# A change to a kernel

A Trainium2 kernel in raw Bass. Each change is traced through the code before it is run; then its result is given, and at the end why.

## The inputs

The reference program's inputs, by name, type and shape:

~~~text
L0_attn_x: float32 [4, 1024, 256]
L0_attn_Wq: float32 [256, 256]
L0_attn_Wk: float32 [256, 256]
L0_attn_Wv: float32 [256, 256]
L0_attn_Wo: float32 [256, 256]
L0_attn_quadrant_weights: float32 [4]
L0_ffn_fast_b: float32 [16, 16]
L0_ffn_w_fc: float32 [1024, 256]
L0_ffn_w_proj: float32 [256, 1024]
L0_ffn_u: float32 [1024, 16]
L0_ffn_v: float32 [16, 256]
L0_ffn_gate: float32 []
L1_attn_A: float32 [256, 16, 16]
L1_attn_Bm: float32 [256, 16]
L1_attn_Cm: float32 [256, 16]
L1_attn_Dm: float32 [256]
L1_attn_ln_w: float32 [256]
L1_attn_ln_b: float32 [256]
L1_attn_W_out: float32 [256, 256]
L1_attn_b_out: float32 [256]
L1_ffn_Wg: float32 [256, 16]
L1_ffn_bg: float32 [16]
L1_ffn_bias: float32 [16]
L1_ffn_W1: float32 [16, 256, 512]
L1_ffn_b1: float32 [16, 512]
L1_ffn_W2: float32 [16, 512, 256]
L1_ffn_b2: float32 [16, 256]
~~~

## The kernel

This version passes the check below. Parts that the changes do not touch are left out, as marked.

~~~python
from collections import namedtuple
from contextlib import ExitStack
import concourse.bass as bass
from concourse import mybir
F32 = mybir.dt.float32
BF16 = mybir.dt.bfloat16
F32R = mybir.dt.float32r
I32 = mybir.dt.int32
U32 = mybir.dt.uint32
ALU = mybir.AluOpType
ACT = mybir.ActivationFunctionType
AX = mybir.AxisListType.X
ds = bass.ds
P = 128
BATCH, SEQ, D = 4, 1024, 256
# ... lines 16 to 21 left out
BANK = 512
EPS = 1e-5
H, HD = 16, 16
HH = HD // 2
HG = 4
UNITS = BATCH * H // HG
UPB = H // HG
KT = SEQ // P
QT = SEQ // P
QC = SEQ // BANK
PARTS = 2
PAIR_Q = [0, 1, 0]
PAIR_K = [0, 0, 1]
KROWS = len(PAIR_Q) * HD
AROWS = KROWS + PARTS
HALF = P // 2
HR = HG // 2
RING = 3
PIECES = 8
E = 16
# ... lines 42 to 93 left out
more = lambda c, k: not isinstance(c, int) or c + k < NC
# ... lines 95 to 103 left out
def transformer_kernel(nc, ins, out):
# ... lines 105 to 125 left out
    with outer:
        ps = outer.enter_context(nc.psum_tensor("ps", [P, 8, BANK], F32))
# ... lines 128 to 131 left out
        inverses = nc.dram_tensor("softmax_inverses", [UNITS // 2, 2 * HG, SEQ], F32, kind="Internal").ap()
# ... lines 133 to 135 left out
        with mid:
            ffw = FeedForwardWeights(sbuf, mid)
            with ExitStack() as st:
# ... lines 139 to 142 left out
                packed = sbuf(st, "packed_sums", [P, 2, 2 * HG * SEQ // P])
                def invert_sums(dve, pair):
                    dve.wait_ge(heads_moved, 16 * 2 * HG * 2 * (pair + 1))
                    nc.vector.reciprocal(packed[:, pair % 2], packed[:, pair % 2]).then_inc(inverted, 1)
                def spread_inverses(sp, pair):
# ... lines 148 to 153 left out
                    sp.dma_start(sums[:], bass.AP(tensor=line.tensor, offset=line.offset, ap=[[SEQ, 2 * HG], [0, HD], [1, SEQ]])).then_inc(sums_spread, 16)
# ... lines 155 to 160 left out
                KQ = [sbuf(st, f"KQ{r}", [P, 2, HR, SEQ], F32R) for r in range(2)]
                queries = lambda r: KQ[r][:, 1].rearrange("p h n -> p (h n)").rearrange("p (b h n) -> p b h n", b=QC, n=BANK)
# ... lines 163 to 165 left out
                def load_qk(sp, u, r, some=range(QK_LOADS)):
                    b, g = u // UPB, u % UPB
                    src = pqk.rearrange("s a k p t -> s a (k p) t").rearrange("s a (g h c) t -> s a g c h t", h=HG, c=HD)
                    for n in some:
                        j, y = n // 2 % len(PAIR_Q), n % 2
                        row = HALF * y + HD * j
                        if n < K_LOADS:
                            to, side, part, start, width = KQ[r][row:row + HD, 0], 1, PAIR_K[j], 0, SEQ
                        else:
                            qc = n // K_LOADS - 1
                            to, side, part, start, width = queries(r)[row:row + HD, qc], 0, PAIR_Q[j], BANK * qc, BANK
                        sp.dma_start(to.bitcast(F32),
                                     src[side, part, ds(g, 1), :, HR * y:HR * (y + 1), ds(SEQ * b + start, width)].rearrange("g c h t -> (g c) h t")).then_inc(kq_loaded[r], 16)
                with ExitStack() as s1:
                    W = sbuf(s1, "w_raw", [P, 3, DK, D])
# ... lines 181 to 205 left out
                with ExitStack() as s2:
# ... lines 207 to 210 left out
                    def banks_free(eng, n):
                        if n < 3 * DK:
                            eng.wait_ge(lo_ready, 2 * DK * NC + n)
                        else:
                            eng.wait_ge(v_kept, NC + 1)
                    att = attention(nc, sem, s2, sbuf, ps, KQ, queries, kq_loaded, load_qk, V, slot, sums, maxima, packed, heads_moved, weighed,
                                    invert_sums, spread_inverses, weigh_heads, ffw, projected, parts_stored, banks_free)
                    with nc.Block() as block:
# ... lines 219 to 240 left out
                        def _(pool):
# ... lines 242 to 251 left out
                            def set_ones(r):
                                pool.wait_ge(norm.rooted, r + 3)
                                for y in range(2):
                                    nc.gpsimd.memset(KQ[r][HALF * y + 32:HALF * (y + 1), 0].rearrange("p h n -> p (h n)").bitcast(F32), 1.0).then_inc(ones_set, 1)
# ... lines 256 to 264 left out
                        def _(dve):
# ... lines 266 to 283 left out
                            half = W[:, Wk].rearrange("p k (h a c) -> p k h a c", h=H, a=2)
# ... lines 285 to 288 left out
                            for a in range(2):
                                for k in range(DK):
                                    nc.vector.scalar_tensor_tensor(half[:, k, :, a, :], wk[:, k, :, 0, :], quad[:, 2 * a:2 * a + 1],
# ... lines 292 to 393 left out
class AttentionMaxima:
    def __init__(self, sbuf, stack):
        QH = QT // QC
        self.mx = sbuf(stack, "mx", [P, RING, HG * QT])
        self.nmp = sbuf(stack, "nmp", [P, QC, 2, PARTS, HR * QH])
# ... lines 399 to 450 left out
def output_projection(nc, sem, sbuf, ps, X, slot, weighed, invert_sums, spread_inverses, weigh_heads, ident, ffw):
    wfT, wpT, pscale, wf, wp, u, fb, v, gate, sc = ffw.wfT, ffw.wpT, ffw.pscale, ffw.wf, ffw.wp, ffw.u, ffw.fb, ffw.v, ffw.gate, ffw.sc
    with ExitStack() as s0:
# ... lines 454 to 460 left out
        two = lambda bank: ps[:, bank:bank + 2].rearrange("p a n -> p (a n)")
# ... lines 462 to 464 left out
        with nc.Block() as block:
# ... lines 466 to 472 left out
            def _(act):
# ... lines 474 to 478 left out
                for half, bank in enumerate((6, 2)):
                    act.wait_ge(t_done, half + 1)
                    nc.scalar.copy(flat(wpT[:])[:, half * FH:(half + 1) * FH], two(bank)).then_inc(t_hi, 1)
                for half, bank in enumerate((0, 4)):
                    act.wait_ge(t_done, half + 3)
                    nc.scalar.copy(wfT[0][:, half], two(bank)).then_inc(t_hi, 1)
# ... lines 485 to 487 left out
            def _(dve):
# ... lines 489 to 499 left out
                for half, bank in enumerate((0, 4)):
                    dve.wait_ge(t_hi, half + 3)
                    nc.vector.tensor_tensor(wfT[1][:, half], two(bank), wfT[0][:, half].bitcast(F32), op=ALU.subtract).then_inc(t_lo, 1)
            @block.tensor
            def _(pe):
# ... lines 505 to 527 left out
                for half, bank in enumerate((6, 2)):
                    if bank == 2:
                        pe.wait_ge(o_added, NC)
                    for k in range(FK):
                        kk, o = divmod(k + half * FK, DK)
                        last = nc.tensor.transpose(ps[:, bank + k // 4, (k % 4) * P:(k % 4 + 1) * P], wp[:, o, kk * P:(kk + 1) * P], ident[:])
                    last.then_inc(t_done, 1)
                for half, bank in enumerate((0, 4)):
                    if bank == 4:
                        pe.wait_ge(f_rows, FK)
                    for k in range(FK):
                        last = nc.tensor.transpose(ps[:, bank + k // 4, (k % 4) * P:(k % 4 + 1) * P], wf[:, k, half * P:(half + 1) * P], ident[:])
# ... lines 540 to 559 left out
        two = lambda bank: ps[:, bank:bank + 2].rearrange("p a n -> p (a n)")
# ... lines 561 to 705 left out
def ssm(nc, sem, sbuf, ps, X, ident, ssi, bm_in, cm_in, dm_in, lnw_in, lnb_in, wout_in, bout_in, by_k):
# ... lines 707 to 709 left out
    W = GC * NT
# ... lines 711 to 1187 left out
def moe(nc, sem, sbuf, ps, X, ident, out_tiles, wg_in, bg_in, bias_in, w1_in, b1_in, w2_in, b2_in):
# ... lines 1189 to 1191 left out
    with ExitStack() as st:
# ... lines 1193 to 1441 left out
        with ExitStack() as s1:
# ... lines 1443 to 1457 left out
            of_tile = lambda eng, k: eng.value_load(owner[0:1, ds(k, 1)] if not isinstance(k, int) else owner[0:1, k:k + 1], min_val=0, max_val=E - 1)
# ... lines 1459 to 1467 left out
            with nc.Block() as block:
# ... lines 1469 to 1490 left out
                def _(act):
                    def body(k, r):
# ... lines 1493 to 1495 left out
                        if not is_first(k):
                            half(k - 1, 1 - z)
                        if not (isinstance(k, int) and k == MT - 1):
                            first_weights(k + 1, 1 - z)
                    def first_weights(k, z):
                        e = of_tile(act, k)
                        nc.scalar.copy(w1[:, z].rearrange("p k h -> p (k h)"), W1[:, ds(e, 1)].rearrange("p a k h -> p (a k h)")).then_inc(w1_kept, 1)
                    def half(k, z):
                        e = of_tile(act, k)
                        act.wait_ge(ht_done, k + 1)
                        for j in range(HK):
                            nc.scalar.activation(hT[:, z, j], ps[:, HA_BANK[z], j * P:(j + 1) * P], ACT.Relu, bias=b1T[:, ds(EK * e + j, 1)]).then_inc(hta_kept, 1)
# ... lines 1508 to 1510 left out
                    half(MT - 1, (MT - 1) % 2)
                @block.vector
                def _(dve):
                    def outputs(k, r):
                        z = r % 2
                        e = of_tile(dve, k)
# ... lines 1517 to 1520 left out
                    def body(k, r):
                        z = r % 2
                        e = of_tile(dve, k)
# ... lines 1524 to 1533 left out
                def _(pe):
# ... lines 1535 to 1540 left out
                    def second(k, z):
                        e = of_tile(pe, k)
# ... lines 1543 to 1613 left out
def attention(nc, sem, stack, sbuf, ps, KQ, queries, kq_loaded, load_qk, V, slot, sums, maxima, packed, heads_moved, weighed, invert_sums, spread_inverses, weigh_heads, ffw, projected, parts_stored, banks_free):
    kept = sums
    VO = sbuf(stack, "VO", [P, 2, KT, HG, 2 * HD])
    KQ.append(sbuf(stack, f"KQ{RING - 1}", [P, 2, HR, SEQ], F32R))
    PR = sbuf(stack, "PR", [P, 2, HG, BANK])
    OT = sbuf(stack, "OT", [P, SEQ])
    mx, nmp, nmT = maxima.mx, maxima.nmp, maxima.nmT
    SLOTS, PAIRS = 3, 2
    MAX_BANK, ST_BANK, OT_BANK = 0, 2 * PAIRS, 2 * PAIRS + SLOTS
# ... lines 1623 to 1628 left out
    STEPS = QC * KT
    BLOCKS, MAXES = STEPS * HG, HG * QT
    ROWS = 2 * (P // 32)
    MOVES = 2 * HG
    order = [(HR * y + x, q) for q in range(QT) for x in range(HR) for y in (1, 0)]
    LOADS = (2 + 2 * QC) * len(PAIR_Q)
    QH = QT // QC
    AHEAD = HG * QH
# ... lines 1637 to 1639 left out
    PART = BANK // WPARTS
    max_bank = lambda u, t: MAX_BANK + 2 * ((MAXES * u + t) % PAIRS)
    st_bank = lambda u, s: ST_BANK + (BLOCKS * u + s) % SLOTS
    half = lambda h, n: slice(HALF * (h // HR), HALF * (h // HR) + n)
    of_tile = lambda kq, h, q: kq[half(h, KROWS), q // QH, h % HR, q % QH * P:(q % QH + 1) * P]
    def vector(dve):
        def reduce(u, t):
            h, q = order[t]
            b = max_bank(u, t)
            dve.wait_ge(max_done, MAXES * u + t + 1)
# ... lines 1650 to 1655 left out
        for u in range(UNITS):
            for t in range(MAXES):
# ... lines 1658 to 1660 left out
                groups, past = divmod(MAXES * u + t + 1, AHEAD)
# ... lines 1662 to 1664 left out
    def scalar(act):
        def keep_heads(u, qc, part):
# ... lines 1667 to 1669 left out
            nc.scalar.copy(OT[:, qc * BANK + part * PART:qc * BANK + (part + 1) * PART],
# ... lines 1671 to 1674 left out
        for u in range(UNITS):
            for s in range(BLOCKS):
                step, h = s // HG, s % HG
# ... lines 1678 to 1689 left out
    def gpsimd(pool):
# ... lines 1691 to 1694 left out
        for y in range(2):
            nc.gpsimd.memset(KQ[RING - 1][HALF * y + 32:HALF * (y + 1), 0].rearrange("p h n -> p (h n)").bitcast(F32), 1.0).then_inc(ones_ready, 1)
        pool.wait_ge(ones_ready, 2)
        def negated_rows(u, qc):
# ... lines 1699 to 1701 left out
            pool.wait_ge(red_done, MAXES * u + AHEAD * (qc + 1))
# ... lines 1703 to 1705 left out
            pool.wait_ge(nm_hi, n)
            nc.gpsimd.tensor_tensor(lo.bitcast(F32R), found, hi, op=ALU.subtract).then_inc(nm_lo, 1)
        def values(u):
            if u > 0:
                pool.wait_ge(vo_ready, KT * u)
            if u > 1:
                pool.wait_ge(pv_done, WPARTS * STEPS * (u - 1))
            b, g = u // UPB, u % UPB
            for kt in range(KT):
                nc.gpsimd.tensor_copy(VO[:, u % 2, kt, :, 0:HD],
                                      V[:, KT * (b + 1) + kt, HG * HD * g:HG * HD * (g + 1)].rearrange("p (h c) -> p h c", h=HG)).then_inc(vo_ready, 1)
        for u in range(2):
            values(u)
        for u in range(UNITS):
            for qc in range(QC):
                negated_rows(u, qc)
                if u < 2:
                    ffw.quantise(nc, pool, kept, QC * u + qc)
            if 0 < u < UNITS - 1:
                values(u + 1)
            if u > 2 and u % 2 == 1:
                pool.wait_ge(vo_ready, KT * min(u + 2, UNITS))
                weigh_heads(pool, (u - 3) // 2)
                pool.wait_ge(weighed, PIECES * ((u - 1) // 2))
    def sync(sp):
        def rows(u, qc):
            sp.wait_ge(nm_turned, QC * u + qc + 1)
            for g in range(P // 32):
                for y in range(2):
                    row, of = HALF * y + KROWS, 32 * g + 16 * y
                    src = nmT[of:of + PARTS * HR * QH, qc]
                    dst = queries(u % RING)[row:row + PARTS, qc].rearrange("a h (q n) -> a (h q) n", n=P)[:, :, 32 * g:32 * (g + 1)]
                    sp.dma_start(dst.bitcast(F32), src).then_inc(row_loaded[u % RING], 16)
        def heads(u):
            sp.wait_ge(ot_kept, WPARTS * QC * (u + 1))
            b, g = u // UPB, u % UPB
            pair = u // 2
            for h in range(HG):
                to = HALF * (g % 2) + HD * h
                one = 2 * HD * h + HD
                sp.dma_start(slot(b)[to:to + HD, g // 2], OT[2 * HD * h:2 * HD * h + HD, :]).then_inc(heads_moved, 16)
                sp.dma_start(packed[to:to + HD, pair % 2], OT[one:one + 1, :].rearrange("a (r n) -> a r n", r=HD)).then_inc(heads_moved, 16)
        projected(sp)
        ffw.load(sp)
        for h in range(2):
            parts_stored(sp, h)
        rows(0, 0)
        for u in range(UNITS):
            if u == 0:
                sp.wait_ge(ones_ready, 2)
            if u > 0:
                heads(u - 1)
            for some in (range(LOADS // 2), range(LOADS // 2, LOADS)):
                if u + 2 < UNITS:
                    sp.wait_ge(st_done, BLOCKS * u)
                    load_qk(sp, u + 2, (u + 2) % RING, some)
                if some.start == 0:
                    rows(u, 1)
            if u + 1 < UNITS:
                rows(u + 1, 0)
            if u == 2:
                sp.wait_ge(ffw.steps, ffw.quantised)
            if u > 0 and u % 2 == 0:
                spread_inverses(sp, u // 2 - 1)
        heads(UNITS - 1)
    def first_pass(pe, u, t, k):
        h, q = order[t]
        if k == 0:
            if t == 0:
                pe.wait_ge(kq_loaded[u % RING], 16 * LOADS * (u // RING + 1))
            if MAXES * u + t >= PAIRS:
                pe.wait_ge(red_done, MAXES * u + t - PAIRS + 1)
        kq = KQ[u % RING]
        made = nc.tensor.matmul(ps[:, max_bank(u, t) + k], of_tile(queries(u % RING), h, q),
                                kq[half(h, KROWS), 0, h % HR, k * BANK:(k + 1) * BANK], start=True, stop=True)
        if k == QC - 1:
            made.then_inc(max_done, 1)
    def first_maximum(pe, t):
        if t > 0:
            banks_free(pe, 2 * t)
# ... lines 1786 to 1791 stand in the diff
            if k == 0:
                pe.wait_ge(red_done, min(ahead - PAIRS + 1, MAXES * UNITS))
            nc.tensor.matmul(ps[:, MAX_BANK + 2 * (ahead % PAIRS) + k], of_tile(queries((UNITS - 1) % RING), h, q),
                             kq[half(h, KROWS), 0, h % HR, k * BANK:(k + 1) * BANK], start=True, stop=True)
        def weigh(u, step, part):
            kt = step % KT
            if part == 0:
                pe.wait_ge(exp_done, BLOCKS * u + HG * (step + 1))
                if step < KT:
                    pe.wait_ge(vo_ready, KT * u + kt + 1)
            kept_before = WPARTS * (QC * u + step // KT)
            if kt == 0 and part == 0 and kept_before > 0:
                pe.wait_ge(ot_kept, kept_before)
            if kt == KT - 1 and part > 0:
                pe.wait_ge(ot_kept, kept_before + part)
            cols = slice(part * PART, (part + 1) * PART)
            for h in range(HG):
# ... lines 1809 to 1818 stand in the diff
            for s in range(BLOCKS):
                step, h = s // HG, s % HG
                kt, qc = step % KT, step // KT
                if kt == 0 and h == 0:
                    pe.wait_ge(row_loaded[u % RING], 16 * ROWS * (QC * (u // RING) + qc + 1))
                if BLOCKS * u + s >= SLOTS:
                    pe.wait_ge(exp_done, BLOCKS * u + s - SLOTS + 1)
                nc.tensor.matmul(ps[:, st_bank(u, s)], kq[half(h, AROWS), 0, h % HR, kt * P:(kt + 1) * P],
                                 queries(u % RING)[half(h, AROWS), qc, h % HR], start=True, stop=True).then_inc(st_done, 1)
                t, k = divmod(s, QC)
                ahead = MAXES * u + AHEAD + t + LEAD
                if ahead < MAXES * UNITS:
                    first_pass(pe, ahead // MAXES, ahead % MAXES, k)
                else:
                    again(ahead, k)
                if h % (HG // WPARTS) == HG // WPARTS - 1 and STEPS * u + step > 0:
                    weigh(u if step > 0 else u - 1, (step - 1) % STEPS, h // (HG // WPARTS))
        for part in range(WPARTS):
            weigh(UNITS - 1, STEPS - 1, part)
    return EnginePrograms(vector, scalar, gpsimd, sync, tensor, first_maximum)
_INS = ['L0_attn_x', 'L0_attn_Wq', 'L0_attn_Wk', 'L0_attn_Wv', 'L0_attn_Wo', 'L0_attn_quadrant_weights',
        'L0_ffn_fast_b', 'L0_ffn_w_fc', 'L0_ffn_w_proj', 'L0_ffn_u', 'L0_ffn_v', 'L0_ffn_gate',
        'L1_attn_A', 'L1_attn_Bm', 'L1_attn_Cm', 'L1_attn_Dm', 'L1_attn_ln_w', 'L1_attn_ln_b', 'L1_attn_W_out', 'L1_attn_b_out',
        'L1_ffn_Wg', 'L1_ffn_bg', 'L1_ffn_bias', 'L1_ffn_W1', 'L1_ffn_b1', 'L1_ffn_W2', 'L1_ffn_b2']
def kernel(**inputs):
    import numpy as np
    import concourse.bacc as bacc
    from concourse.bass_utils import run_bass_kernel_spmd
    nc = bacc.Bacc("TRN2", target_bir_lowering=False, num_devices=1)
    nc.disable_value_cache = True
    arrays, args = {}, []
    for name in _INS:
        a = np.ascontiguousarray(inputs[name])
        if a.ndim == 0:
            a = a.reshape(1)
        arrays[f"in_{name}"] = a
        args.append(nc.dram_tensor(f"in_{name}", a.shape, mybir.dt.from_np(a.dtype), kind="ExternalInput").ap())
    out = nc.dram_tensor("out", (BATCH, SEQ, D), F32, kind="ExternalOutput").ap()
    transformer_kernel(nc, args, out)
    r = run_bass_kernel_spmd(nc, [arrays], core_ids=[0])
    return r.results[0]["out"]
~~~

## The check

Each version is built for the chip and then run in the instruction-level simulator with its race detector on. The run must end, and the outputs must be finite and agree with the reference within bounds. A version can fail by a data race, a semaphore race, a deadlock, NaN or inf, wrong values, a read of memory that it has not written, or a refusal by the build. The simulator fills memory that was never written with NaN and refuses most reads of bytes that still belong to an earlier tile.

## Change 1, to the kernel above

~~~diff
--- before.py
+++ after.py
@@ -1786,6 +1786,10 @@
         for k in range(QC):
             first_pass(pe, 0, t, k)
     def tensor(pe):
+        def beside(t, k):
+            h, q = order[t]
+            other = (h + HR) % HG
+            nc.tensor.matmul(ps[:, ST_BANK + k], of_tile(queries(0), other, q), KQ[0][half(other, KROWS), 0, other % HR, k * BANK:(k + 1) * BANK], start=True, stop=True)
         def again(ahead, k):
             h, q = order[ahead % MAXES]
             kq = KQ[(UNITS - 1) % RING]
@@ -1809,10 +1813,11 @@
                 last = nc.tensor.matmul(ps[2 * HD * h:2 * HD * (h + 1), OT_BANK, cols], VO[:, u % 2, kt, h], PR[:, kt % 2, h, cols],
                                         start=(kt == 0 and part == 0), stop=(kt == KT - 1), skip_group_check=True)
             last.then_inc(pv_done, 1)
+        banks_free(pe, 2 * PAIRS)
         for t in range(PAIRS, AHEAD + LEAD):
             for k in range(QC):
                 first_pass(pe, t // MAXES, t % MAXES, k)
-        banks_free(pe, 2 * PAIRS)
+                beside(t % MAXES, k)
         banks_free(pe, 2 * PAIRS + SLOTS)
         for u in range(UNITS):
             kq = KQ[u % RING]
~~~

### Trace

1. The diff, hunk by hunk.
- Hunk 1 adds `beside(t, k)`: one matmul with `start=True, stop=True` into `ps[:, ST_BANK + k]`, reading `queries(0)` and `KQ[0]` for head `other = (h + HR) % HG`. It carries no semaphore.
- Hunk 2 moves `banks_free(pe, 2 * PAIRS)` from after the opening `first_pass` loop to before it, and calls `beside(t % MAXES, k)` after each `first_pass`. It touches `lo_ready` and banks 4 and 5.

2. Constants. PAIRS = 2, SLOTS = 3, so MAX_BANK = 0, ST_BANK = 4, OT_BANK = 7. QC = 2, QH = 4, AHEAD = 16, MAXES = 32, HR = 2, KROWS = 48, HALF = 64. `wpT` copies and `k in range(DK)` fit D = 256, so DK = 2 is taken; its definition and LEAD are left out. `beside` writes bank 4 for k = 0 and bank 5 for k = 1. `max_bank` gives 0 or 2, plus k, so the maxima stay in banks 0 to 3.

3. Shapes and legality. `order` starts (2,0), (0,0), (3,0), (1,0). At t = 2, h = 3, other = 1: `of_tile` gives partitions 0:48, 128 columns; the moving operand is `KQ[0][0:48, 0, 1, k*512:(k+1)*512]`. At t = 3, h = 1, other = 3, partitions 64:112. At t = 15, (1,3), other = 3, q // QH = 0. Both operands are F32R SBUF starting on the same partition, and the output is 128 by 512 fp32, one bank. This fits the one-bank limit of the Trainium skill, "PSUM — Partial Sum Buffer".

4. Who wrote the bytes read? `load_qk` writes rows `HALF * y + HD * j`, that is 0:48 and 64:112, for both heads of each half. `first_pass` at t == 0 waits `kq_loaded[0] >= 16 * 18 * 1 = 288`, all LOADS. That wait runs in `first_maximum`, earlier on PE, because the loop starts at t = 2. `set_ones` fills rows 32:64 of `KQ[r][..., 0]` before the load overwrites 32:48, and that order is unchanged. Every read is of written memory.

5. Does the sync engine write `KQ[0]` during `beside`? `rows(0, 0)` writes rows 48:50 and 112:114 of the queries, outside `half(other, 48)`. The reload of ring 0 is `load_qk(sp, 3, 0)` at u = 1, after `st_done >= 64`, from score matmuls issued later on PE. The Trainium skill, "TensorE: Matmul & The Clock Gate", says matmuls start and end in program order, so those increments cover the `beside` reads.

6. Are banks 4 and 5 free of projection readers? `banks_free(pe, 4)` waits `lo_ready >= 2*DK*NC + 4`. What does n count? `first_maximum` calls `banks_free(pe, 2 * t)` for t = 1, so n = 2, before writing banks 2 and 3, and writes banks 0 and 1 at t = 0. So n names the first bank about to be written. In the passing code n = 4 preceded the first write to ST_BANK = 4, and n = 7 = OT_BANK goes to `v_kept >= NC + 1`. The doubt: does n = 4 also cover bank 5? n = 2 covers banks 2 and 3 together. Since the n = 7 wait followed at once, the old code does not prove that n = 4 alone frees bank 5. The projection lines that increment `lo_ready` and read these banks are left out, so no conflict can be shown from the printed lines.

7. Can the earlier wait deadlock? `lo_ready` comes from the projection, whose matmuls precede `tensor` on PE. The DVE `reduce` loop waits on `max_done` only inside `vector`; `first_maximum` already waits on `lo_ready + 2` after one maximum. No printed line makes `lo_ready` depend on `max_done` above 2. A wait on a rising count, met sooner, adds no new increment or clear.

8. Same-engine neighbours. Each `beside` overwrites bank 4 or 5 from alternating row tiles (0 and 64). Between two writes to bank 4 stand three other matmuls; the adjacent `first_pass` uses the other row half and a different bank. The builder's handling of repeated unread PE writes is not printed; `again` repeats the same pattern on banks 0 to 3.

9. Values. The first score matmul into `st_bank(0, 0)` = 4 has `start=True` and overwrites the whole bank; ACT reads only after `st_done`. The `beside` results never reach an output, and `red_done`, `max_done` counts are untouched.

10. Weighing. No fault is certain. The riskiest new access is the write to bank 5 at t = 2, k = 1, guarded by the moved `banks_free(pe, 2 * PAIRS)`, ahead of `banks_free(pe, 2 * PAIRS + SLOTS)`. If n = 4 leaves a projection reader on bank 5, a data race would come first. On the printed lines the moved wait is the guard for ST_BANK, and the forecast is a pass.

Verdict before the run: it passes the check (chance of passing: 62 in 100).

### Result

The version failed with a data race.

~~~text
PsumBankConflict: PSUM bank conflict (core 0): PE WRITE(ps) and the earlier PE WRITE(ps) both use PSUM bank 4, partitions 0-31, and nothing orders them: the earlier instruction is PE instruction #454 and engine PE is only synchronized with PE instructions through #440. PSUM collision: two Tensor Engine matmuls from different row tiles (stationary operands at SBUF partitions 0 and 64, tiling mode 64x128) write the same PSUM bank quadrant (partitions 0-127 and 0-127) without ordering. The PE array runs different row tiles of one tiling mode concurrently; on trn2 this is NRT error 1004 (PSUM_COLLISION) at 4 or more fp32 columns per matmul and silently wrong sums at 1-2 columns.
Prior Instruction I-6268 :  PE Matmult out=[dt.float32@ps_set+2048:[[4096, 128], [1, 512]]] in=[dt.float32r@KQ0_set+1024:[[4096, 48], [1, 512]], dt.float32r@KQ0_set+2560:[[4096, 48], [1, 128]]] start_tensor_calc=True stop_tensor_calc=True tile_size=(64, 128) tile_position=(0, 0) 
Current Instruction I-6273 :  PE Matmult out=[dt.float32@ps_set+2048:[[4096, 128], [1, 512]]] in=[dt.float32r@KQ0_set+263168:[[4096, 48], [1, 512]], dt.float32r@KQ0_set+264704:[[4096, 48], [1, 128]]] start_tensor_calc=True stop_tensor_calc=True tile_size=(64, 128) tile_position=(64, 0) 
~~~

## Trying a fix

The prior write is `beside(2, 0)`: `ps` offset 2048 is bank 4, and `KQ0` offsets 1024 and 2560 are head 1 at partition 0. The current one is `beside(3, 0)`: 263168 is 64 * 4096 + 1024, head 3 at partition 64. The added `ST_BANK + k` thus gives each bank both row tiles; k = 1 repeats this on bank 5. The `red_done` wait at t = 3 reaches only the maximum of t = 1. Step 8 counted intervening matmuls, which order nothing here. A repair must fix one row tile per bank, into the scores too. Scores s = 0 and s = 1 use heads 0 and 1, row tile 0, on banks 4 and 5; s = 2 uses head 2, tile 64, on bank 6. Banks 4 and 6 fit; bank 6 needs the second `banks_free` first.

~~~diff
--- before.py
+++ after.py
@@ -1790,5 +1790,5 @@
             h, q = order[t]
             other = (h + HR) % HG
-            nc.tensor.matmul(ps[:, ST_BANK + k], of_tile(queries(0), other, q), KQ[0][half(other, KROWS), 0, other % HR, k * BANK:(k + 1) * BANK], start=True, stop=True)
+            nc.tensor.matmul(ps[:, ST_BANK + 2 * (other // HR)], of_tile(queries(0), other, q), KQ[0][half(other, KROWS), 0, other % HR, k * BANK:(k + 1) * BANK], start=True, stop=True)
         def again(ahead, k):
             h, q = order[ahead % MAXES]
@@ -1815,9 +1815,9 @@
             last.then_inc(pv_done, 1)
         banks_free(pe, 2 * PAIRS)
+        banks_free(pe, 2 * PAIRS + SLOTS)
         for t in range(PAIRS, AHEAD + LEAD):
             for k in range(QC):
                 first_pass(pe, t // MAXES, t % MAXES, k)
                 beside(t % MAXES, k)
-        banks_free(pe, 2 * PAIRS + SLOTS)
         for u in range(UNITS):
             kq = KQ[u % RING]
~~~

Heads 0 and 1 now write bank 4 only, heads 2 and 3 bank 6 only, whatever LEAD is. The scores at s = 0 and s = 2 continue each bank's row tile; s = 3 returns to bank 4 with tile 64, but behind `exp_done` of s = 0. The new risk is the earlier `v_kept` wait: its increments are left out, yet likely come from projection work before the attention programs. Bank 6 is still first written after both waits. A pass is likely. Chance of passing: 86 in 100.

The patched version passed the check.

The passing run confirms the bank choice together with the earlier second `banks_free`; neither was tested alone, and the patched version was not run on a chip. The patch cures the fault. It gives up the opening maxima's overlap with whatever precedes `v_kept`, whose left-out increments the forecast guessed at. "A repair must fix one row tile per bank" is too strong: a semaphore wait between the two writes would also do.

## Why change 1 failed

The deciding rule is in the message and in the Trainium skill, "PSUM — Partial Sum Buffer", which agree: different row tiles of one tiling mode may not use one bank quadrant at once, software must synchronise them, and a collision gives error 1004 at 4 or more fp32 columns per matmul and silently wrong sums at 1-2.

Before the change each maxima bank had one row tile, as `order` and `max_bank` flip with the same parity, and the score matmuls that change row tile on a bank wait on `exp_done`.

Whether this pair, with three matmuls between, overlaps on a chip was not tested; the results of both writes are discarded, so the harm of this pair would be the error status. If the left-out `LEAD` is even, the last `beside` writes banks 4 and 5 from row tile 64, and scores 0 and 1 then write them from row tile 0 with no wait on those writes, so there a score could be at stake too.

The trace in hindsight. Step 8 saw the alternating row tiles and let them go. It never asked which earlier write the `red_done` wait covers, and step 5's program order does not exclude overlap between row tiles.

Step 8's closing claim, "`again` repeats the same pattern on banks 0 to 3", holds for unread writes but is false for row tiles. `again` uses `2 * (ahead % PAIRS) + k`, and the row half flips with the same parity, so banks 0 and 1 see rows from 64 and banks 2 and 3 rows from 0.

Step 10 ranked the bank 5 doubt of step 6 first. No run shows that race, and in the patched version `beside` does not write bank 5. The counts 288 and 64 recount correctly.

To carry over. When an added matmul uses a row tile, list bank, written quadrants and stationary start partition for consecutive trips and for the next other writer of the bank. Where one bank quadrant is written from two row tiles of one tiling mode, find, between the two writes, an explicit drain or a wait on an increment that shows the earlier write complete.
